# A change to a kernel

A Trainium2 kernel in raw Bass. Each change is traced through the code before it is run; then its result is given, and at the end why.

## The inputs

The reference program's inputs, by name, type and shape:

~~~text
x: float32 [2, 1024, 256]
cond_1024: float32 [2, 256]
L0_attn_Wq: float32 [256, 256]
L0_attn_Wk: float32 [256, 256]
L0_attn_Wv: float32 [256, 256]
L0_attn_conv_q: float32 [256, 4]
L0_attn_conv_k: float32 [256, 4]
L0_attn_conv_v: float32 [256, 4]
L0_attn_Wb: float32 [256, 4]
L0_attn_fir_s: float32 [256, 3]
L0_attn_fir_m: float32 [256, 15]
L0_attn_fir_l: float32 [256, 64]
L0_attn_gW1: float32 [5376, 512]
L0_attn_gb1: float32 [512]
L0_attn_gW2: float32 [512, 20]
L0_attn_gb2: float32 [20]
L0_attn_log_tau: float32 [4]
L0_attn_eps_logit: float32 [4, 5]
L0_attn_norm_w: float32 [64]
L0_attn_Wo: float32 [256, 256]
L0_cond2_W: float32 [256, 512]
L0_cond2_b: float32 [256]
L0_cond2_alpha: float32 [256]
L0_ffn_gate_w: float32 [8, 256]
L0_ffn_gate_b: float32 [8]
L0_ffn_w1: float32 [8, 1024, 256]
L0_ffn_b1: float32 [8, 1024]
L0_ffn_w2: float32 [8, 256, 1024]
L0_ffn_b2: float32 [8, 256]
~~~

## The kernel

This version passes the check below. Parts that the changes do not touch are left out, as marked.

~~~python
# ... lines 1 to 5 stand in the diff
F32 = mybir.dt.float32
ALU = mybir.AluOpType
ACT = mybir.ActivationFunctionType
AX = mybir.AxisListType
P = 128
B, T, D = 2, 1024, 256
C = D // P
J = C * B
H, DV = 4, 64
NP = 5
NS = 4
SUB = 4
DT = 0.001
PER_DT = float(np.float32(1) / np.float32(DT))
KQ = 4
FIR = (3, 15, 64)
FPAD = max(FIR)
CH = 64
# ... lines 24 to 26 left out
N = 512
# ... lines 28 to 30 left out
EARLY = 3
# ... lines 32 to 34 left out
def load_and_spike(nc, d, m):
    PARTS = 2
    TU = T // PARTS
    SU = TU * SUB
    UNITS = PARTS * J
    RING = J
    HALF = float(1.5 * 2 ** 23)
    I16 = mybir.dt.int16
    with ExitStack() as own:
        sb = lambda n, s, t=F32: own.enter_context(nc.sbuf_tensor("spike_" + n, s, t))
# ... lines 45 to 54 stand in the diff
        spikes = [sb(f"spikes{i}", [P, SU], I16) for i in range(RING)]
# ... lines 56 to 63 left out
        pick = sb("pick", [P, 2 * P])
        W_TILES = NS * NP * H * DV // P
        W_CHUNK = 5
        CHUNKS = W_TILES // W_CHUNK
# ... lines 68 to 81 stand in the diff
        block = own.enter_context(nc.Block())
# ... lines 83 to 95 stand in the diff
                nc.gpsimd.memset(count[i][:, 0:2], 0.0).then_inc(edge_set, 1)
                nc.gpsimd.memset(over[i][:, 0:2], 0.0).then_inc(edge_set, 1)
            nc.gpsimd.memset(low[:], -(1.0 - 2.0 ** -24)).then_inc(edge_set, 1)
# ... lines 99 to 109 stand in the diff
            def widen(u):
                i = u % RING
                act.wait_ge(rated, u + 1)
# ... lines 113 to 125 stand in the diff
                act.wait_ge(scanned2, u + 1)
                nc.scalar.activation(over[i][:, 2:], volt[i][:], ACT.Identity, bias=mid_up[:]).then_inc(flagged, 1)
            def emit(u):
                part, j = divmod(u, J)
                act.wait_ge(corrected, u + 1)
                nc.scalar.activation(m.hs[:, j, part * TU:(part + 1) * TU],
# ... lines 132 to 154 left out
            act.wait_ge(w_used, CHUNKS)
            nc.scalar.copy(m.w1s[:], w_bank[:]).then_inc(w_used, 1)
            act.wait_ge(w_used, CHUNKS + 1)
# ... lines 158 to 164 stand in the diff
                    pair, a = divmod(ch * W_CHUNK + i, NS // 2)
                    at = P - 64 * a - pair
                    last = nc.tensor.matmul(w_bank[:], pick[:, at:at + P], wbuf[:, ch % 2, i, :],
                                            start=(ch == 0 and i == 0), stop=(ch == CHUNKS - 1 and i == W_CHUNK - 1))
                last.then_inc(w_used, 1)
            pe.wait_ge(checked, 2 * UNITS)
# ... lines 171 to 199 stand in the diff
                if u >= RING:
                    dve.wait_ge(spiked, u - RING + 1)
                nc.vector.tensor_tensor(spikes[i][:], count[i][:, 2:], count[i][:, 1:1 + SU],
                                        ALU.subtract).then_inc(counted, 1)
                dve.wait_ge(counted, u + 1)
                dve.wait_ge(spread, u + 1)
# ... lines 206 to 238 left out
            with dve.If(wrong > 0):
                nc.vector.tensor_copy(v, v0[:]).then_inc(exact, 1)
                with dve.Fori(0, T) as t:
                    for k in range(SUB):
                        at = t * (6 * SUB + 1) + (6 * k + 1)
# ... lines 244 to 254 left out
                        dve.wait_ge(exact, at + 5)
                        nc.vector.tensor_tensor(v, u, s, ALU.subtract).then_inc(exact, 1)
                    nc.vector.tensor_scalar(m.hs[:, :, bass.ds(t, 1)].rearrange("p j o -> p (j o)"), s, PER_DT, None,
                                            ALU.mult).then_inc(exact, 1)
            dve.wait_ge(joined, 4)
def project(nc, d, m):
# ... lines 261 to 295 stand in the diff
        @block.sync
# ... lines 297 to 309 stand in the diff
            def sums(u):
                i = u // J
                pe.wait_ge(sq_ready, u + 2)
                for x in (u, u + 1):
                    for n in range(HALVES):
                        at = (x % 2 * HALVES + n) * 32
# ... lines 316 to 318 left out
            def betas(tiles):
                for a in tiles:
                    b, i = divmod(a, TILES)
                    for k in range(C):
                        last = nc.tensor.matmul(pb[0][:, a * H:(a + 1) * H], m.hs[:, k * B + b, i * P:(i + 1) * P],
# ... lines 324 to 333 stand in the diff
                for n in range(HALVES):
                    for k in range(C):
                        last = nc.tensor.matmul(pj[u % 2][:, n * N:(n + 1) * N], w[:, i, k, c * P:(c + 1) * P],
                                                m.hs[:, k * B + b, n * N:(n + 1) * N],
# ... lines 338 to 345 stand in the diff
                if u in SPREAD_AT:
                    for g in range(*SPREAD_AT[u]):
                        which = g // GROUPS
                        if g == 0:
# ... lines 350 to 358 stand in the diff
            nc.gpsimd.memset(pre[:, :, 0:KQ - 1], 0.0).then_inc(padded, 1)
            nc.gpsimd.memset(m.v[:, :, 0:FPAD], 0.0).then_inc(padded, 1)
            pool.wait_ge(padded, 2)
        @block.scalar
        def _(act):
            def silu(u):
                i, j = UNITS[u]
                act.wait_ge(conv_ready, u + 1)
                nc.scalar.activation(dst[i](j), y[:, u % 2, :], ACT.Silu).then_inc(silu_ready, 1)
                if u < NORMED:
                    if u >= 2:
# ... lines 370 to 376 stand in the diff
                act.wait_ge(proj_ready, u + 1)
# ... lines 378 to 387 stand in the diff
                    which = ROOT_AT.index(u)
                    act.wait_ge(sum_ready, 2 * which + 2)
# ... lines 390 to 396 stand in the diff
                        for half in range(2):
                            to = m.beta[e * DV:(e + 1) * DV].rearrange("p (i h) (c b) -> p i h c b", h=2, b=B)
                            nc.scalar.activation(to[:, :, half], by_head[half * DV:(half + 1) * DV, :, :, :, e],
                                                 ACT.Sigmoid).then_inc(beta_ready, 1)
            silu(len(UNITS) - 1)
# ... lines 402 to 414 stand in the diff
                    nc.vector.scalar_tensor_tensor(out, pre[:, u % 2, k:k + T], wc[:, i, c, k:k + 1], out,
                                                   ALU.mult, ALU.add).then_inc(conv_step if k < KQ - 1 else conv_ready, 1)
                if u in ROOT_AT:
                    which = ROOT_AT.index(u)
                    dve.wait_ge(root_ready, which + 1)
                    nc.vector.reciprocal(rn[which][:], nrm[:]).then_inc(rn_ready, 1)
                if u in SPREAD_AT:
                    for g in range(*SPREAD_AT[u]):
# ... lines 423 to 429 stand in the diff
    WINDOWS = B * CHUNKS
    G = 4
    PER = N // P
    STEP = PER * G
    STEPS = D // STEP
    RING = 3
    S_TAPS = FIR[0]
    with ExitStack() as own:
        sb = lambda n, s: own.enter_context(nc.sbuf_tensor("fir_" + n, s, F32))
        sem = lambda n: m.middle.enter_context(nc.semaphore("fir_" + n))
# ... lines 440 to 444 left out
        v_bank, y_bank, z_bank, s_bank = (
            [own.enter_context(nc.psum_tensor(f"fir_{n}_bank{i}", [P, N], F32)) for i in range(2)] for n in "vyzs")
# ... lines 447 to 456 left out
        LONG_AT = (2, 1)
        block = own.enter_context(nc.Block())
        @block.sync
        def _(sp):
            sp.dma_start(taps[:], d.fir_s.rearrange("(c p) n -> p c n", p=P)).then_inc(taps_in, 16)
            for s in range(STEPS):
# ... lines 463 to 467 left out
                now = slice(s * STEP, (s + 1) * STEP)
# ... lines 469 to 482 left out
        def _(pe):
            for i in range(V_BANKS):
                if i >= 2:
                    pe.wait_ge(vt_ready, i - 1)
                for w in range(2 * i, 2 * i + 2):
                    b, t0 = w // CHUNKS, w % CHUNKS * CH
                    for c in range(C):
                        at = w % 2 * D + c * P
# ... lines 491 to 504 left out
            def turned(n):
# ... lines 506 to 512 left out
            def short_turned(i):
# ... lines 514 to 516 left out
                for a in range(2 * i, 2 * i + 2):
                    b, t0 = divmod(a * P, T)
                    for c in range(C):
                        at = a % 2 * D + c * P
# ... lines 521 to 548 left out
        def _(dve):
# ... lines 550 to 554 left out
            for k in range(1, S_TAPS):
                off = FPAD - S_TAPS + 1 + k
# ... lines 557 to 562 left out
            for n in range(STEPS):
                dve.wait_ge(z_psum, n + 1)
                for f in range(2):
                    for half in range(2):
                        to = m.path[half * CH:(half + 1) * CH, :, LONG_AT[f], n * STEP:(n + 1) * STEP]
                        z = z_bank[n % 2][f * CH:(f + 1) * CH].rearrange("p (r q i h) -> p i r q h", r=PER, q=G, h=2)
                        nc.vector.tensor_copy(to.rearrange("p i (r q) -> p i r q", q=G),
                                              z[:, :, :, :, half]).then_inc(z_ready, 1)
            dve.wait_ge(z_ready, 4 * STEPS)
def attend(nc, d, m):
    g = m.mix
    PH = NP * H
# ... lines 575 to 586 stand in the diff
        tmp = sb("mix_tmp", [P, 4, PH])
# ... lines 588 to 595 stand in the diff
        bank = lambda n: own.enter_context(nc.psum_tensor("delta_" + n, [P, N], F32))
        wide = lambda x: x[:, 0:J * CH].rearrange("p (j t) -> p j t", j=J)
# ... lines 598 to 612 stand in the diff
                                max(n - FROM + 1, 0) * EARLY_TILES // (CHUNKS - FROM))
        block = own.enter_context(nc.Block())
        @block.sync
        def _(sp):
            sp.dma_start(upto[:], d.c_upto).then_inc(upto_in, 16)
            sp.dma_start(raw_in[:, 0, 0:H], d.log_tau.partition_broadcast(P)).then_inc(g.small_in, 16)
# ... lines 619 to 626 left out
        def _(pool):
            for e in range(2):
                nc.gpsimd.memset(tt[blk(e, 1), :, 0:BLK], 0.0).then_inc(cleared, 1)
            pool.wait_ge(cleared, 2)
            nc.gpsimd.memset(g.st[:], 0.0).then_inc(g.st_set, 1)
# ... lines 632 to 674 stand in the diff
                for j in range(J):
                    for e in range(2):
                        last = nc.tensor.matmul(out[hd(e), j, :], lhs(e, j), rhs(e, j), start=(start and j == 0),
                                                stop=True, skip_group_check=True)
# ... lines 679 to 688 left out
            def rest_v(n):
                i, half = divmod(n, 2)
                for e in range(2):
                    v = m.path[hd(half), :, NP - 1, :].rearrange("p (b i) (c e v) -> p i e c b v", b=B, c=C, e=2)[:, i, e]
                    last = nc.tensor.matmul(r_bank[hd(e)].rearrange("p (c b) v -> p c b v", b=B), m.eye[hd(half), hd(half)], v,
                                            start=True, stop=True, skip_group_check=True)
                if n == 0:
                    last.then_inc(r_psum, 1)
            def rest_k(n):
                pe.wait_ge(state_ready, n)
                by_pair(r_bank, lambda e, j: m.k[hd(e), j, now(n)], lambda e, j: state[n % 2][hd(e), j, :], False, r_psum)
# ... lines 700 to 705 stand in the diff
                    pe.wait_ge(o_ready, 2 * n)
                    by_pair(o_bank, lambda e, j: m.q[hd(e), j, now(n)], lambda e, j: state[n % 2][hd(e), j, :], True, None)
# ... lines 708 to 723 left out
            for n in range(CHUNKS):
# ... lines 725 to 738 left out
                if n == HALF - 3:
                    mids(1)
                if n == HALF - 2:
                    lows(1)
        @block.scalar
# ... lines 744 to 752 stand in the diff
                for g in range(MIDS):
                    act.wait_ge(mid_psum, h * MIDS + g + 1)
                    for e in range(2):
                        nc.scalar.mul(mid[blk(e, 1), g * CJ // MIDS:(g + 1) * CJ // MIDS, :].rearrange("p x c -> p (x c)"),
                                      p_bank[g][blk(e, 1), :], -1.0).then_inc(mid_ready, 1)
            def low_out(h):
                for g in range(MIDS):
                    act.wait_ge(low_psum, h * MIDS + g + 1)
                    for e in range(2):
# ... lines 762 to 774 stand in the diff
            raw_out(0)
            raw_out(1)
            act.wait_ge(g.small, 2)
            nc.scalar.activation(tmp[:, 1, 0:H], tmp[:, 0, 0:H], ACT.Exp, scale=-1.0).then_inc(g.soft_exp, 1)
            act.wait_ge(g.soft_exp, 1)
            nc.scalar.activation(tmp[:, 2, 0:H], tmp[:, 1, 0:H], ACT.Ln, bias=m.ones[:, 0:1]).then_inc(g.soft_exp, 1)
            nc.scalar.activation(tmp[:, 3, :], raw_in[:, 1, :], ACT.Sigmoid).then_inc(g.soft_exp, 1)
# ... lines 782 to 787 stand in the diff
                nc.scalar.copy(rest[n % 2][:], r_bank).then_inc(rest_ready, 1)
# ... lines 789 to 791 left out
                nc.scalar.copy(us[n % 2][:], u_bank).then_inc(us_ready, 1)
# ... lines 793 to 796 left out
                for e in range(2):
                    to = m.path[hd(half), :, NP - 2, :].rearrange("p (b i) (c e v) -> p i e c b v", b=B, c=C, e=2)[:, i, e]
                    nc.scalar.mul(to, o_bank[hd(e)].rearrange("p (c b) v -> p c b v", b=B), -1.0).then_inc(o_ready, 1)
                for a in early(n):
                    square(a)
                if n == HALF - 3:
# ... lines 803 to 831 stand in the diff
                dve.wait_ge(set_, 2 * h + 2)
            def grow(h, q):
                left, w = BLK - 1 - q, q + 1
                more = grown[:, 0:left * w].rearrange("p (i c) -> p i c", c=w)
# ... lines 836 to 840 left out
                nc.vector.tensor_tensor(inv[:, q + 1:, 0:w], inv[:, q + 1:, 0:w], more, ALU.subtract).then_inc(inv_ready, 1)
            def send(h):
                dve.wait_ge(inv_ready, (h + 1) * (BLK - 1))
                nc.vector.tensor_tensor(inv[:], inv[:], beta[:].unsqueeze(1).broadcast_to([P, BLK, BLK]),
                                        ALU.mult).then_inc(inv_scaled, 1)
# ... lines 846 to 858 stand in the diff
                                        ALU.mult).then_inc(loc_ready, 1)
            def sums(a):
                at = lambda x: g.st[:, a, x:x + EARLY * H]
                by_head = lambda x: x.rearrange("q n (h v) -> q (n h) v", v=DV)
                nc.vector.tensor_reduce(at(0), by_head(m.path[:, a, 0:EARLY]), AX.X, ALU.add)
# ... lines 864 to 898 left out
            for n in range(1, CHUNKS):
# ... lines 900 to 907 left out
                    dve.wait_ge(g.st_set, 2)
# ... lines 909 to 915 stand in the diff
    PH = NP * H
    sb = lambda n, s: life.enter_context(nc.sbuf_tensor("mix_" + n, s, F32))
    sem = lambda n: m.whole.enter_context(nc.semaphore("mix_" + n))
    g.st = sb("st", [P, B * T // P, P])
    g.w1h = sb("w1h", [P, C, HF])
    g.itau = sb("itau", [P, PH])
    g.eps = sb("eps", [P, PH])
    g.keep = sb("keep", [P, PH])
    g.small_in, g.w1h_in, g.w1s_scaled, g.b1_in, g.st_set, g.small, g.soft_exp, g.sq_ready, g.sums = map(sem, (
        "small_in", "w1h_in", "w1s_scaled", "b1_in", "st_set", "small", "soft_exp", "early_sq", "early_sums"))
    m.mix = g
def mix(nc, d, m):
    TILES = N // P
    CHUNKS = B * T // N
    PH = NP * H
    g = m.mix
    with ExitStack() as own:
        sb = lambda n, s: own.enter_context(nc.sbuf_tensor("mix_" + n, s, F32))
        sem = lambda n: m.whole.enter_context(nc.semaphore("mix_" + n))
        sq = sb("path_sq", [P, 2, NP, D])
# ... lines 936 to 942 left out
        top = sb("top", [P, TILES * H])
# ... lines 944 to 985 left out
        def _(act):
            def square(a):
                if a >= 2:
                    act.wait_ge(s.sq_sums, a - 1)
                now = late(a)
# ... lines 991 to 1000 left out
            def norm(n):
                act.wait_ge(s.sq_sums, TILES * (n + 1))
                st = g.st[:, n * TILES:(n + 1) * TILES]
# ... lines 1004 to 1091 left out
        def _(dve):
            def sums(a):
                now = late(a)
                at = lambda x: g.st[:, a, x:x + PH].rearrange("q (p h) -> q p h", h=H)[:, now.start:]
# ... lines 1096 to 1179 left out
def recur(nc, d, m):
    SWEEPS, TOL = 7, 1.6e-5
    HALVES = T // N
    UNITS = B * HALVES * C
    ALL = SWEEPS * UNITS
    with ExitStack() as own:
        sb = lambda n, s: own.enter_context(nc.sbuf_tensor("recur_" + n, s, F32))
        sem = lambda n: m.whole.enter_context(nc.semaphore("recur_" + n))
# ... lines 1188 to 1210 left out
        RING = 4
# ... lines 1212 to 1221 left out
        def at(u):
            b, t0, c = unit(u)
            return state[u // UNITS % 2][:, c * B + b, 1 + t0:1 + t0 + N]
# ... lines 1225 to 1416 left out
def experts(nc, d, m, out):
# ... lines 1418 to 1420 left out
    with ExitStack() as own:
        sb = lambda n, s: own.enter_context(nc.sbuf_tensor("moe_" + n, s, F32))
        sem = lambda n: m.whole.enter_context(nc.semaphore("moe_" + n))
# ... lines 1424 to 1430 left out
        before = sb("before", [P, P])
# ... lines 1432 to 1434 left out
        line = sb("line", [P, P])
        token = sb("token", [P, TILES])
        lg = sb("x_lg", [P, TILES, E])
        top = sb("x_top", [P, TILES])
# ... lines 1439 to 1455 left out
        RING = 4
        row = sb("row", [P, RING, D])
# ... lines 1458 to 1472 left out
        x_in = [sem(f"x_in{i}") for i in range(2)]
# ... lines 1474 to 1729 left out
def constants():
    eye = np.eye(P, dtype=np.float32)
    i = np.arange(P)
    row, col = i[:, None], i[None, :]
    upto = -(row[:, 0:1] % CH <= col[0:1, 0:CH]).astype(np.float32)
    pick = np.zeros((P, 2 * P), np.float32)
    pick[0:DV, P] = 1
    pick[DV:P, P + 32] = 1
    heads = np.zeros((P, 2, 32), np.float32)
    spread = np.zeros((P, 2 * J, P), np.float32)
# ... lines 1740 to 1753 left out
def bands(taps):
    k = taps.shape[1]
    at = np.arange(P)[:, None] - CH - np.arange(CH)[None, :] + k - 1
    inside = (at >= 0) & (at < k)
    return np.where(inside, taps[:, np.clip(at, 0, k - 1)], np.float32(0)).transpose(1, 0, 2)
def layer_kernel(nc, ins, out):
    d = namedtuple("Inputs", ins)(**ins)
    with ExitStack() as ctx:
        def sb(name, shape, life=ctx):
            return life.enter_context(nc.sbuf_tensor(name, shape, F32))
# ... lines 1764 to 1772 left out
        m.xT = sb("xT", [P, J, T])
        consts_in = ctx.enter_context(nc.semaphore("consts_in"))
# ... lines 1775 to 1780 stand in the diff
                    sp.dma_start(m.eye[:], d.c_eye).then_inc(consts_in, 16)
# ... lines 1782 to 1788 left out
# ... lines 1789 to 1795 stand in the diff
                m.beta = sb("beta", [P, CHUNKS, J], delta)
# ... lines 1797 to 1840 left out
~~~

## The check

Each version is built for the chip and then run in the instruction-level simulator with its race detector on. The run must end, and the outputs must be finite and agree with the reference within bounds. A version can fail by a data race, a semaphore race, a deadlock, NaN or inf, wrong values, a read of memory that it has not written, or a refusal by the build. The simulator fills memory that was never written with NaN and refuses most reads of bytes that still belong to an earlier tile.

## Change 1, to the kernel above

~~~diff
--- before.py
+++ after.py
@@ -1,5 +1,6 @@
 from collections import namedtuple
 from contextlib import ExitStack
+import math
 import numpy as np
 import concourse.bass as bass
 from concourse import mybir
@@ -45,10 +46,10 @@
         sem = lambda n: m.early.enter_context(nc.semaphore("spike_" + n))
         v0 = sb("v0", [P, J])
         v_start = sb("v_start", [P, J])
-        rate1 = [sb(f"rate1_{i}", [P, TU]) for i in range(2)]
+        rate1 = [m.mix.w1h[:, i] for i in range(2)]
         rate4 = [sb(f"rate4_{i}", [P, TU]) for i in range(2)]
         rate = [sb(f"rate{i}", [P, SU]) for i in range(RING)]
-        line = [sb(f"line{i}", [P, SUB, TU]) for i in range(2)]
+        line = [sb(f"line{i}", [P, TU, SUB]) for i in range(2)]
         volt = [sb(f"volt{i}", [P, SU]) for i in range(RING)]
         count = [sb(f"count{i}", [P, 2 + SU], I16) for i in range(RING)]
         over = [sb(f"over{i}", [P, 2 + SU], I16) for i in range(RING)]
@@ -68,14 +69,15 @@
         wbuf = sb("wbuf", [P, 2, W_CHUNK, HF])
         w_bank = own.enter_context(nc.psum_tensor("w_bank", [P, HF], F32))
         bad_sum = own.enter_context(nc.psum_tensor("bad_sum", [P, 2 * UNITS], F32))
-        (x_in, edge_set, w_used, started, rated, rated4, spread, summed, lined, rounded,
+        (v_in, pick_in, next_in, edge_set, w_used, started, rated, rated4, spread, summed, lined, rounded,
          counted, scanned2, flagged, recounted, corrected, scanned3, checked, spiked, joined,
          exact) = map(sem, (
-             "x_in", "edge_set", "w_used", "started", "rated", "rated4", "spread", "summed",
+             "v_in", "pick_in", "next_in", "edge_set", "w_used", "started", "rated", "rated4", "spread", "summed",
              "lined", "rounded", "counted", "scanned2", "flagged", "recounted", "corrected", "scanned3", "checked",
              "spiked", "joined", "exact"))
         w_in = [sem(f"gate_w_in{i}") for i in range(2)]
-        m.done_with = [x_in, edge_set, w_used, started, rated, rated4, spread, summed, lined, rounded, counted, scanned2,
+        x_in = [sem(f"x_in{j}") for j in range(J)]
+        m.done_with = [*x_in, v_in, pick_in, next_in, edge_set, w_used, started, rated, rated4, spread, summed, lined, rounded, counted, scanned2,
                        flagged, recounted, corrected, scanned3, checked, spiked, joined, exact, *w_in]
         w_stat = d.gW1[D:, :].rearrange("(k p) n -> p k n", p=P)
         x_of = lambda u: m.xT[:, u % J, u // J * TU:(u // J + 1) * TU]
@@ -83,13 +85,21 @@
         @block.sync
         def _(sp):
             for c in range(C):
-                sp.dma_start(m.xT[:, c * B:(c + 1) * B, :], d.xT[c * P:(c + 1) * P]).then_inc(x_in, 16)
-                sp.dma_start(v0[:, c * B:(c + 1) * B], d.condT[c * P:(c + 1) * P]).then_inc(x_in, 16)
-            sp.dma_start(pick[:], d.c_pick).then_inc(x_in, 16)
+                sp.dma_start(v0[:, c * B:(c + 1) * B], d.condT[c * P:(c + 1) * P]).then_inc(v_in, 16)
+            for j in range(J):
+                c, b = divmod(j, B)
+                sp.dma_start(m.xT[:, j, :], d.xT[c * P:(c + 1) * P, b]).then_inc(x_in[j], 16)
+            sp.dma_start(pick[:], d.c_pick).then_inc(pick_in, 16)
             for ch in range(CHUNKS):
                 if ch >= 2:
                     sp.wait_ge(w_used, ch - 1)
                 sp.dma_start(wbuf[:, ch % 2], w_stat[:, ch * W_CHUNK:(ch + 1) * W_CHUNK, :]).then_inc(w_in[ch % 2], 16)
+            for i, (a, cw) in enumerate(((d.Wq, d.conv_q), (d.Wk, d.conv_k), (d.Wv, d.conv_v))):
+                sp.dma_start(m.w_qkv[:, i], a.rearrange("(c p) n -> p c n", p=P)).then_inc(next_in, 16)
+                sp.dma_start(m.w_conv[:, i], cw.rearrange("(c p) n -> p c n", p=P)).then_inc(next_in, 16)
+            sp.dma_start(m.w_beta, d.Wb.rearrange("(c p) n -> p c n", p=P)).then_inc(next_in, 16)
+            sp.dma_start(m.heads, d.c_heads).then_inc(next_in, 16)
+            sp.wait_ge(next_in, 8 * 16)
         @block.gpsimd
         def _(pool):
             for i in range(RING):
@@ -99,11 +109,19 @@
             nc.gpsimd.memset(mid[:], -0.5).then_inc(edge_set, 1)
             nc.gpsimd.memset(mid_up[:], -0.5 + 2.0 ** -24).then_inc(edge_set, 1)
             pool.wait_ge(edge_set, 2 * RING + 3)
+            for u in range(UNITS):
+                i = u % 2
+                pool.wait_ge(rated, u + 1)
+                pool.wait_ge(summed, u + 1)
+                for k in range(SUB - 2, -1, -1):
+                    nc.gpsimd.tensor_tensor(line[i][:, :, k], line[i][:, :, k + 1], rate1[i], ALU.subtract).then_inc(lined, 1)
+                    pool.wait_ge(lined, (SUB - 1) * u + SUB - 1 - k)
         @block.scalar
         def _(act):
             act.wait_ge(edge_set, 2 * RING + 3)
-            act.wait_ge(x_in, 5 * 16)
             def slope(u):
+                if u < J:
+                    act.wait_ge(x_in[u], 16)
                 if u >= 2:
                     act.wait_ge(summed, u - 1)
                 nc.scalar.activation(rate4[u % 2][:], x_of(u), ACT.Relu, scale=float(SUB * DT)).then_inc(rated4, 1)
@@ -113,13 +131,13 @@
                 if u >= RING:
                     act.wait_ge(scanned3, u - RING + 1)
                 nc.scalar.copy(rate[i][:].rearrange("p (t s) -> p t s", s=SUB),
-                               rate1[u % 2][:].unsqueeze(2).broadcast_to([P, TU, SUB])).then_inc(spread, 1)
+                               rate1[u % 2].unsqueeze(2).broadcast_to([P, TU, SUB])).then_inc(spread, 1)
             def first_count(u):
                 i = u % RING
-                act.wait_ge(lined, u + 1)
+                act.wait_ge(lined, (SUB - 1) * (u + 1))
                 if u >= RING:
                     act.wait_ge(corrected, u - RING + 1)
-                nc.scalar.activation(count[i][:, 2:].rearrange("p (t s) -> p s t", s=SUB), line[u % 2][:], ACT.Relu,
+                nc.scalar.activation(count[i][:, 2:], line[u % 2][:].rearrange("p t s -> p (t s)"), ACT.Relu,
                                      bias=mid[:]).then_inc(rounded, 1)
             def flag(u):
                 i = u % RING
@@ -158,7 +176,7 @@
             act.wait_ge(spiked, UNITS)
         @block.tensor
         def _(pe):
-            pe.wait_ge(x_in, 5 * 16)
+            pe.wait_ge(pick_in, 16)
             for ch in range(CHUNKS):
                 pe.wait_ge(w_in[ch % 2], 16 * (ch // 2 + 1))
                 for i in range(W_CHUNK):
@@ -171,29 +189,26 @@
             nc.tensor.matmul(bad_sum[:], m.ones[:], bad[:], start=True, stop=True).then_inc(joined, 1)
         @block.vector
         def _(dve):
-            dve.wait_ge(x_in, 5 * 16)
+            dve.wait_ge(v_in, C * 16)
             dve.wait_ge(edge_set, 2 * RING + 3)
             nc.vector.tensor_copy(v_start[:], v0[:]).then_inc(started, 1)
             dve.wait_ge(started, 1)
             def lines(u):
                 part, j = divmod(u, J)
                 i = u % 2
+                if u < J:
+                    dve.wait_ge(x_in[u], 16)
                 if u >= 2:
                     dve.wait_ge(spread, u - 1)
+                    dve.wait_ge(lined, (SUB - 1) * (u - 1))
                 if part:
                     dve.wait_ge(started, u - RING + 2)
-                nc.vector.tensor_scalar(rate1[i][:], x_of(u), 0.0, DT, ALU.max, ALU.mult).then_inc(rated, 1)
+                nc.vector.tensor_scalar(rate1[i], x_of(u), 0.0, DT, ALU.max, ALU.mult).then_inc(rated, 1)
                 dve.wait_ge(rated4, u + 1)
                 if u >= 2:
                     dve.wait_ge(rounded, u - 1)
-                nc.vector.tensor_tensor_scan(line[i][:, SUB - 1, :], rate4[i][:], rate4[i][:], v_start[:, j:j + 1],
+                nc.vector.tensor_tensor_scan(line[i][:, :, SUB - 1], rate4[i][:], rate4[i][:], v_start[:, j:j + 1],
                                              ALU.add, ALU.bypass).then_inc(summed, 1)
-                dve.wait_ge(rated, u + 1)
-                dve.wait_ge(summed, u + 1)
-                for k in range(SUB - 1):
-                    last = nc.vector.scalar_tensor_tensor(line[i][:, k, :], rate1[i][:], float(k + 1 - SUB),
-                                                          line[i][:, SUB - 1, :], ALU.mult, ALU.add)
-                last.then_inc(lined, 1)
             def second_scan(u):
                 i, j = u % RING, u % J
                 dve.wait_ge(rounded, u + 1)
@@ -261,35 +276,35 @@
     with ExitStack() as own:
         sb = lambda n, s: own.enter_context(nc.sbuf_tensor("proj_" + n, s, F32))
         sem = lambda n: m.middle.enter_context(nc.semaphore("proj_" + n))
-        w = sb("wqkv", [P, 3, C, D])
-        wc = sb("wconv", [P, 3, C, KQ])
-        wb4 = sb("wb4", [P, C, H])
+        w, wc, wb4, heads = m.w_qkv, m.w_conv, m.w_beta, m.heads
         pre = sb("pre", [P, 2, KQ - 1 + T])
         y = sb("y", [P, 2, T])
         sq = sb("sq", [P, 2, T])
         HALVES = T // N
         GROUPS = J * HALVES
-        heads = sb("heads", [P, 2, 32])
-        spread = m.mix.st[:].rearrange("p a n -> p (a n)")[:, 0:GROUPS * P].rearrange("p (g n) -> p g n", n=P)
+        spread = m.mix.w1h[:].rearrange("p c n -> p (c n)").rearrange("p (g n) -> p g n", n=P)
         nrm = sb("nrm", [P, N])
         rn = [sb(f"rn{i}", [P, N]) for i in range(2)]
         pj = [own.enter_context(nc.psum_tensor(f"pj{i}", [P, T], F32)) for i in range(2)]
         ps = [own.enter_context(nc.psum_tensor(f"ps{i}", [P, N], F32)) for i in range(2)]
         pb = [own.enter_context(nc.psum_tensor(f"pb{i}", [P, N], F32)) for i in range(2)]
-        (wk_in, w_in, small_in, spread_in, padded, proj_ready, pre_ready, tap_ready, conv_step, conv_ready, silu_ready,
+        (spread_in, padded, proj_ready, pre_ready, first_tap, tap_ready, conv_step, conv_ready, silu_ready,
          sq_ready, sum_ready, root_ready, rn_ready, spread_psum, unit_ready, beta_psum, beta_ready) = map(sem, (
-             "wk_in", "w_in", "small_in", "spread_in", "padded", "proj_ready", "pre_ready", "tap", "conv_step", "conv_ready",
+             "spread_in", "padded", "proj_ready", "pre_ready", "first_tap", "tap", "conv_step", "conv_ready",
              "silu_ready", "sq_ready", "sum_ready", "root_ready", "rn_ready", "spread_psum", "unit_ready", "beta_psum",
              "beta_ready"))
-        m.done_in_project = [wk_in, w_in, small_in, spread_in, padded, proj_ready, pre_ready, tap_ready, conv_step, conv_ready,
+        m.done_in_project = [spread_in, padded, proj_ready, pre_ready, first_tap, tap_ready, conv_step, conv_ready,
                              silu_ready, sq_ready, sum_ready, root_ready, rn_ready, spread_psum, unit_ready, beta_psum,
                              beta_ready]
         UNITS = [(i, j) for i in (1, 0, 2) for j in range(J)]
         LENGTHS = (m.k, m.q)
         NORMED = 2 * J
         TILES = T // P
-        ROOT_AT = (6, 9)
-        SPREAD_AT = {7: (0, 4), 8: (4, 8), 10: (8, 12), 11: (12, 16)}
+        ROOT_AT = (5, 9)
+        SPREAD_AT = {7: (0, 3), 8: (3, 6), 9: (6, 8), 10: (8, 12), 11: (12, 16)}
+        TAPS_FROM = 2 * J
+        room = lambda g: (pb[0], pb[1], ps[0])[g % 3] if g < GROUPS else (pb[0], pb[1], ps[0], ps[1])[g % 4]
+        again = lambda g: g - 3 if g < GROUPS else {8: 6, 9: 7, 10: 5}.get(g, g - 4)
         BETA_AT = {u: range((u - 1) * B * TILES // 6, u * B * TILES // 6) for u in range(1, 7)}
         dst = [lambda j: m.q[:, j, :], lambda j: m.k[:, j, :], lambda j: m.v[:, j, FPAD:]]
         block = own.enter_context(nc.Block())
@@ -297,13 +312,6 @@
         def _(sp):
             for x in m.done_with:
                 sp.sem_clear(x)
-            sp.dma_start(w[:, 1], d.Wk.rearrange("(c p) n -> p c n", p=P)).then_inc(wk_in, 16)
-            for i, cw in enumerate((d.conv_q, d.conv_k, d.conv_v)):
-                sp.dma_start(wc[:, i], cw.rearrange("(c p) n -> p c n", p=P)).then_inc(small_in, 16)
-            sp.dma_start(wb4[:], d.Wb.rearrange("(c p) n -> p c n", p=P)).then_inc(small_in, 16)
-            sp.dma_start(heads[:], d.c_heads).then_inc(small_in, 16)
-            sp.dma_start(w[:, 0], d.Wq.rearrange("(c p) n -> p c n", p=P)).then_inc(w_in, 16)
-            sp.dma_start(w[:, 2], d.Wv.rearrange("(c p) n -> p c n", p=P)).then_inc(w_in, 16)
             sp.dma_start(spread, d.c_spread).then_inc(spread_in, 16)
         @block.tensor
         def _(pe):
@@ -324,10 +332,6 @@
                                                 wb4[:, k, :], start=(k == 0), stop=(k == C - 1))
                 last.then_inc(beta_psum, 1)
             for u, (i, j) in enumerate(UNITS):
-                if u == 0:
-                    pe.wait_ge(wk_in, 16)
-                if u == J:
-                    pe.wait_ge(w_in, 32)
                 if u >= 2:
                     pe.wait_ge(pre_ready, u - 1)
                 c, b = divmod(j, B)
@@ -338,8 +342,6 @@
                                                 start=(k == 0), stop=(k == C - 1))
                 last.then_inc(proj_ready, 1)
                 if u in BETA_AT:
-                    if u == 1:
-                        pe.wait_ge(small_in, 5 * 16)
                     betas(BETA_AT[u])
                 if u in (3, 5, 7, 9):
                     sums(u - 3)
@@ -350,9 +352,9 @@
                             pe.wait_ge(spread_in, 16)
                             pe.wait_ge(beta_ready, 4)
                         pe.wait_ge(rn_ready, which + 1)
-                        if g >= 2:
-                            pe.wait_ge(unit_ready, g - 1)
-                        nc.tensor.matmul(pb[g % 2][:], spread[:, g % GROUPS, :], rn[which][:], start=True,
+                        if again(g) >= 0:
+                            pe.wait_ge(unit_ready, again(g) + 1)
+                        nc.tensor.matmul(room(g)[:], spread[:, g % GROUPS, :], rn[which][:], start=True,
                                          stop=True).then_inc(spread_psum, 1)
         @block.gpsimd
         def _(pool):
@@ -370,7 +372,6 @@
                         act.wait_ge(sum_ready, u // 2)
                     act.wait_ge(silu_ready, u + 1)
                     nc.scalar.activation(sq[:, u % 2, :], dst[i](j), ACT.Square).then_inc(sq_ready, 1)
-            act.wait_ge(small_in, 5 * 16)
             act.wait_ge(padded, 1)
             for u, (i, j) in enumerate(UNITS):
                 c = j // B
@@ -378,10 +379,10 @@
                 if u >= 2:
                     act.wait_ge(conv_ready, u - 1)
                 nc.scalar.copy(pre[:, u % 2, KQ - 1:], pj[u % 2][:]).then_inc(pre_ready, 1)
-                act.wait_ge(pre_ready, u + 1)
-                if u >= 2:
+                if u >= TAPS_FROM:
+                    act.wait_ge(pre_ready, u + 1)
                     act.wait_ge(silu_ready, u - 1)
-                nc.scalar.activation(y[:, u % 2, :], pre[:, u % 2, 0:T], ACT.Copy, scale=wc[:, i, c, 0:1]).then_inc(tap_ready, 1)
+                    nc.scalar.activation(y[:, u % 2, :], pre[:, u % 2, 0:T], ACT.Copy, scale=wc[:, i, c, 0:1]).then_inc(tap_ready, 1)
                 if u:
                     silu(u - 1)
                 if u in ROOT_AT:
@@ -390,7 +391,7 @@
                     if which:
                         act.wait_ge(rn_ready, 1)
                     nc.scalar.activation(nrm[:], ps[which][:], ACT.Sqrt, bias=m.eps6[:]).then_inc(root_ready, 1)
-                if u == 6:
+                if u == 7:
                     act.wait_ge(beta_psum, len(BETA_AT))
                     by_head = pb[0][:, 0:B * TILES * H].rearrange("p (b i c e) -> p i c b e", b=B, i=TILES, c=C)
                     for e in range(2):
@@ -402,13 +403,18 @@
             act.wait_ge(silu_ready, len(UNITS))
         @block.vector
         def _(dve):
-            dve.wait_ge(small_in, 5 * 16)
             dve.wait_ge(padded, 1)
             for u, (i, j) in enumerate(UNITS):
                 c = j // B
                 out = y[:, u % 2, :]
                 dve.wait_ge(pre_ready, u + 1)
-                dve.wait_ge(tap_ready, u + 1)
+                if u < TAPS_FROM:
+                    if u >= 2:
+                        dve.wait_ge(silu_ready, u - 1)
+                    nc.vector.tensor_scalar(out, pre[:, u % 2, 0:T], wc[:, i, c, 0:1], None, ALU.mult).then_inc(first_tap, 1)
+                    dve.wait_ge(first_tap, u + 1)
+                else:
+                    dve.wait_ge(tap_ready, u + 1 - TAPS_FROM)
                 for k in range(1, KQ):
                     if k > 1:
                         dve.wait_ge(conv_step, (KQ - 2) * u + k - 1)
@@ -423,7 +429,7 @@
                         which, at = divmod(g, GROUPS)
                         dve.wait_ge(spread_psum, g + 1)
                         x = LENGTHS[which][:, at // HALVES, at % HALVES * N:(at % HALVES + 1) * N]
-                        nc.vector.tensor_tensor(x, x, pb[g % 2][:], ALU.mult).then_inc(unit_ready, 1)
+                        nc.vector.tensor_tensor(x, x, room(g)[:], ALU.mult).then_inc(unit_ready, 1)
             dve.wait_ge(unit_ready, 2 * GROUPS)
 def fir(nc, d, m):
     TILES = B * T // P
@@ -575,12 +581,13 @@
     HALF = CHUNKS // 2
     CJ = HALF * J
     BLK = CH // 2
-    PER = N // CH
+    PER = N // BLK
     with ExitStack() as own:
         sb = lambda n, s: own.enter_context(nc.sbuf_tensor("delta_" + n, s, F32))
         sem = lambda n: m.whole.enter_context(nc.semaphore("delta_" + n))
         upto = sb("upto", [P, CH])
-        raw = [sb(f"raw{h}", [P, CJ, CH]) for h in range(2)]
+        raw = [sb(f"raw{h}", [P, 2, CJ, BLK]) for h in range(2)]
+        diag, off = ([x[:, i] for x in raw] for i in range(2))
         below = g.w1h[:].rearrange("p c n -> p (c n)").rearrange("p (i q) -> p i q", q=BLK)
         inv = sb("inv", [P, BLK, BLK])
         raw_in = sb("temperature", [P, 2, PH])
@@ -588,8 +595,9 @@
         grown = sb("grown", [P, BLK * BLK // 2])
         beta = sb("beta_blk", [P, BLK])
         top = sb("top", [P, CJ, BLK])
+        turned = sb("turned", [P, CJ, BLK])
         mid = sb("mid", [P, CJ, BLK])
-        sq = raw[0][:].rearrange("p x t -> p (x t)")[:, 0:2 * EARLY * D].rearrange("p (i n v) -> p i n v", i=2, n=EARLY)
+        sq = raw[0][:].rearrange("p a x t -> p (a x t)")[:, 0:2 * EARLY * D].rearrange("p (i n v) -> p i n v", i=2, n=EARLY)
         tt = m.xT[:].rearrange("p j t -> p (j t)").rearrange("p (x i) -> p x i", i=CH)
         loc, kt, rest, us, state = ([sb(f"{n}{i}", [P, J, CH]) for i in range(2)]
                                     for n in ("loc", "kt", "rest", "us", "state"))
@@ -598,15 +606,15 @@
         p_bank = [bank(f"p_bank{i}") for i in range(2)]
         k_bank, l_bank, r_bank, u_bank, s_bank, o_bank = (
             wide(bank(n)) for n in ("k_bank", "l_bank", "r_bank", "u_bank", "s_bank", "o_bank"))
-        (upto_in, cleared, raw_psum, raw_ready, moved, scaled, set_, grown_ready, inv_ready, inv_scaled, tt_ready,
+        (upto_in, cleared, raw_psum, diag_ready, turned_ready, raw_ready, moved, scaled, set_, grown_ready, inv_ready, inv_scaled, tt_ready,
          top_ready, mid_psum, mid_ready, low_psum, low_ready, k_psum, kt_ready, l_psum, loc_ready, r_psum, rest_ready,
          u_psum, us_ready, s_psum, state_ready, o_psum, o_ready) = map(sem, (
-             "upto_in", "cleared", "raw_psum", "raw_ready", "moved", "scaled", "set", "grown", "inv", "inv_scaled",
+             "upto_in", "cleared", "raw_psum", "diag", "turned", "raw_ready", "moved", "scaled", "set", "grown", "inv", "inv_scaled",
              "tt", "top", "mid_psum", "mid", "low_psum", "low", "k_psum", "kt", "l_psum", "loc", "r_psum", "rest",
              "u_psum", "us", "s_psum", "state", "o_psum", "o"))
         hd = lambda e: slice(e * CH, (e + 1) * CH)
         blk = lambda e, x: slice(e * CH + x * BLK, e * CH + (x + 1) * BLK)
-        RAWS = CJ // PER
+        RAWS = CJ * BLK // N
         MIDS = CJ * BLK // N
         FROM = 5
         early = lambda n: range(max(n - FROM, 0) * EARLY_TILES // (CHUNKS - FROM),
@@ -632,43 +640,54 @@
             pool.wait_ge(g.st_set, 1)
             nc.gpsimd.memset(g.st[:, :, 31:32], 1.0).then_inc(g.st_set, 1)
             pool.wait_ge(g.st_set, 2)
+            for h in range(2):
+                pool.wait_ge(turned_ready, h + 1)
+                for x in range(2):
+                    nc.gpsimd.tensor_copy(tt[blk(1, x), h * CJ:(h + 1) * CJ, x * BLK:(x + 1) * BLK],
+                                          turned[blk(1, x)]).then_inc(tt_ready, 1)
         @block.tensor
         def _(pe):
             now = lambda n: slice(n * CH, (n + 1) * CH)
             def raws(h):
-                for g in range(RAWS):
-                    use = h * RAWS + g
-                    if use >= 2:
-                        pe.wait_ge(raw_ready, use - 1)
+                def product(to, use, row, col):
                     for x in range(PER):
                         n, j = divmod(use * PER + x, J)
                         for e in range(2):
-                            kk = m.k[hd(e), j, now(n)]
-                            last = nc.tensor.matmul(p_bank[g % 2][hd(e), x * CH:(x + 1) * CH], kk, kk, start=(x == 0),
-                                                    stop=True, skip_group_check=True)
-                    last.then_inc(raw_psum, 1)
+                            side = lambda b: m.k[hd(e), j, n * CH + b * BLK:n * CH + (b + 1) * BLK]
+                            last = nc.tensor.matmul(to[blk(e, row), x * BLK:(x + 1) * BLK], side(row), side(col),
+                                                    start=(x == 0), stop=True, skip_group_check=True)
+                    return last
+                for g in range(RAWS):
+                    use = h * RAWS + g
+                    if use:
+                        pe.wait_ge(diag_ready, use)
+                    product(p_bank[0], use, 0, 0)
+                    product(p_bank[0], use, 1, 1).then_inc(raw_psum, 1)
+                    if use:
+                        pe.wait_ge(raw_ready, 2 * use)
+                    product(p_bank[1], use, 0, 1).then_inc(raw_psum, 1)
             def mids(h):
-                pe.wait_ge(top_ready, 2 * h + 2)
-                pe.wait_ge(raw_ready, 2 * RAWS)
+                pe.wait_ge(top_ready, h + 1)
+                pe.wait_ge(raw_ready, 2 * 2 * RAWS)
                 if h:
                     pe.wait_ge(low_ready, 2 * MIDS)
                 for g in range(MIDS):
                     for x in range(CJ // MIDS):
                         cj = g * CJ // MIDS + x
                         for e in range(2):
-                            last = nc.tensor.matmul(p_bank[g][blk(e, 1), x * BLK:(x + 1) * BLK], raw[h][blk(e, 0), cj, BLK:],
+                            last = nc.tensor.matmul(p_bank[g][blk(e, 1), x * BLK:(x + 1) * BLK], off[h][blk(e, 0), cj, :],
                                                     top[blk(e, 0), cj, :], start=(x == 0), stop=True,
                                                     skip_group_check=True)
                     last.then_inc(mid_psum, 1)
             def lows(h):
-                pe.wait_ge(tt_ready, 4 * h + 4)
+                pe.wait_ge(turned_ready, h + 1)
                 for g in range(MIDS):
                     pe.wait_ge(mid_ready, 2 * (h * MIDS + g) + 2)
                     for x in range(CJ // MIDS):
                         cj = g * CJ // MIDS + x
                         for e in range(2):
                             last = nc.tensor.matmul(p_bank[g][blk(e, 0), x * BLK:(x + 1) * BLK], mid[blk(e, 1), cj, :],
-                                                    tt[blk(e, 1), h * CJ + cj, BLK:], start=(x == 0), stop=True,
+                                                    turned[blk(e, 1), cj, :], start=(x == 0), stop=True,
                                                     skip_group_check=True)
                     last.then_inc(low_psum, 1)
             def by_pair(out, lhs, rhs, start, done):
@@ -700,6 +719,7 @@
             def change(n):
                 pe.wait_ge(rest_ready, n + 1)
                 pe.wait_ge(low_ready, 2 * MIDS * (n // HALF + 1))
+                pe.wait_ge(tt_ready, 4 * (n // HALF + 1))
                 by_pair(u_bank, lambda e, j: tt[hd(e), n * J + j, :], lambda e, j: rest[n % 2][hd(e), j, :], True, u_psum)
             def output_state(n):
                 if n:
@@ -744,9 +764,13 @@
         def _(act):
             def raw_out(h):
                 for g in range(RAWS):
-                    act.wait_ge(raw_psum, h * RAWS + g + 1)
-                    nc.scalar.copy(raw[h][:, g * PER:(g + 1) * PER, :].rearrange("p x t -> p (x t)"),
-                                   p_bank[g % 2][:]).then_inc(raw_ready, 1)
+                    now = slice(g * PER, (g + 1) * PER)
+                    act.wait_ge(raw_psum, 2 * (h * RAWS + g) + 1)
+                    nc.scalar.copy(diag[h][:, now, :].rearrange("p x t -> p (x t)"), p_bank[0][:]).then_inc(diag_ready, 1)
+                    act.wait_ge(raw_psum, 2 * (h * RAWS + g) + 2)
+                    for e in range(2):
+                        nc.scalar.copy(off[h][blk(e, 0), now, :].rearrange("p x t -> p (x t)"),
+                                       p_bank[1][blk(e, 0), :]).then_inc(raw_ready, 1)
             def mid_out(h):
                 if h:
                     act.wait_ge(low_psum, MIDS)
@@ -762,13 +786,20 @@
                         at = h * CJ + g * CJ // MIDS
                         nc.scalar.copy(tt[blk(e, 0), at:at + CJ // MIDS, BLK:],
                                        p_bank[g][blk(e, 0), :].rearrange("p (x i) -> p x i", i=BLK)).then_inc(low_ready, 1)
+            def tt_out(h):
+                act.wait_ge(turned_ready, h + 1)
+                if h == 0:
+                    act.wait_ge(cleared, 2)
+                for x in range(2):
+                    nc.scalar.copy(tt[blk(0, x), h * CJ:(h + 1) * CJ, x * BLK:(x + 1) * BLK],
+                                   turned[blk(0, x)]).then_inc(tt_ready, 1)
             def kt_out(n):
                 act.wait_ge(k_psum, n + 1)
                 nc.scalar.mul(kt[n % 2][:], k_bank, -1.0).then_inc(kt_ready, 1)
             def square(a):
                 if a == 0:
                     act.wait_ge(mid_psum, MIDS)
-                    act.wait_ge(moved, 4)
+                    act.wait_ge(moved, 1)
                 if a >= 2:
                     act.wait_ge(g.sums, a - 1)
                 nc.scalar.activation(sq[:, a % 2], m.path[:, a, 0:EARLY], ACT.Square).then_inc(g.sq_ready, 1)
@@ -782,6 +813,7 @@
             kt_out(0)
             mid_out(0)
             low_out(0)
+            tt_out(0)
             for n in range(CHUNKS):
                 i, half = divmod(n, 2)
                 act.wait_ge(r_psum, n + 1)
@@ -803,29 +835,26 @@
                     mid_out(1)
                 if n == HALF - 2:
                     low_out(1)
+                    tt_out(1)
             act.wait_ge(o_ready, 2 * CHUNKS)
         @block.vector
         def _(dve):
             dve.wait_ge(upto_in, 16)
             GROW = 2 * (BLK - 1)
             def fetch(h):
-                dve.wait_ge(raw_ready, RAWS * (h + 1))
+                dve.wait_ge(diag_ready, RAWS * (h + 1))
                 if h:
                     dve.wait_ge(inv_scaled, 1)
-                for e in range(2):
-                    for x in range(2):
-                        nc.vector.transpose(below[blk(e, x)].rearrange("p i q -> p i q"),
-                                            raw[h][blk(e, x), :, x * BLK:(x + 1) * BLK].rearrange("p n i -> p i n")
-                                            ).then_inc(moved, 1)
+                nc.vector.transpose(below, diag[h].rearrange("p n i -> p i n")).then_inc(moved, 1)
                 nc.vector.transpose(beta[:], m.beta[:, h * HALF:(h + 1) * HALF, :].rearrange("p n j -> p (n j)")
                                     ).then_inc(moved, 1)
                 if h:
-                    dve.wait_ge(tt_ready, 4)
-                    dve.wait_ge(top_ready, 2)
+                    dve.wait_ge(turned_ready, 1)
+                    dve.wait_ge(top_ready, 1)
                 nc.vector.memset(inv[:], 0.0).then_inc(set_, 1)
                 dve.wait_ge(set_, 2 * h + 1)
                 nc.vector.memset(inv[:].rearrange("p i c -> p (i c)")[:, ::BLK + 1], 1.0).then_inc(set_, 1)
-                dve.wait_ge(moved, 5 * (h + 1))
+                dve.wait_ge(moved, 2 * (h + 1))
                 nc.vector.tensor_tensor(below[:], below[:], beta[:].unsqueeze(2).broadcast_to([P, BLK, BLK]),
                                         ALU.mult).then_inc(scaled, 1)
                 dve.wait_ge(scaled, h + 1)
@@ -846,13 +875,11 @@
                 dve.wait_ge(inv_scaled, h + 1)
                 if h:
                     dve.wait_ge(mid_psum, MIDS)
-                for e in range(2):
-                    nc.vector.transpose(top[blk(e, 0)].rearrange("p n c -> p c n"),
-                                        inv[blk(e, 0)].rearrange("p r c -> p c r")).then_inc(top_ready, 1)
-                for e in range(2):
-                    for x in range(2):
-                        nc.vector.transpose(tt[blk(e, x), h * CJ:(h + 1) * CJ, x * BLK:(x + 1) * BLK].rearrange("p n r -> p r n"),
-                                            inv[blk(e, x)]).then_inc(tt_ready, 1)
+                nc.vector.transpose(top[:].rearrange("p n c -> p c n"), inv[:].rearrange("p r c -> p c r")).then_inc(top_ready, 1)
+                if h:
+                    dve.wait_ge(low_psum, MIDS)
+                    dve.wait_ge(tt_ready, 4)
+                nc.vector.transpose(turned[:].rearrange("p n r -> p r n"), inv[:]).then_inc(turned_ready, 1)
             def local(n):
                 dve.wait_ge(l_psum, n + 1)
                 nc.vector.tensor_tensor(loc[n % 2][:], l_bank, upto[:].unsqueeze(1).broadcast_to([P, J, CH]),
@@ -909,7 +936,7 @@
                 for a in early(n):
                     sums(a)
             dve.wait_ge(loc_ready, CHUNKS)
-            dve.wait_ge(tt_ready, 8)
+            dve.wait_ge(turned_ready, 2)
             dve.wait_ge(g.sums, EARLY_TILES)
 def mix_room(nc, m, life):
     g = Shared()
@@ -1775,6 +1802,17 @@
         with ExitStack() as attn:
             m.w1s = sb("w1s", [P, HF], attn)
             m.hs = sb("hs", [P, J, T], attn)
+            mix_room(nc, m, attn)
+            room = m.mix.st[:].rearrange("p a n -> p (a n)")
+            at = lambda start, *shape: (room[:, start:start + math.prod(shape)], start + math.prod(shape))
+            m.w_qkv, end = at(0, 3, C, D)
+            m.w_conv, end = at(end, 3, C, KQ)
+            m.w_beta, end = at(end, C, H)
+            m.heads, end = at(end, 2, 32)
+            m.w_qkv = m.w_qkv.rearrange("p (i c n) -> p i c n", i=3, c=C)
+            m.w_conv = m.w_conv.rearrange("p (i c n) -> p i c n", i=3, c=C)
+            m.w_beta = m.w_beta.rearrange("p (c n) -> p c n", c=C)
+            m.heads = m.heads.rearrange("p (r n) -> p r n", r=2)
             with nc.Block() as block:
                 @block.sync
                 def _(sp):
@@ -1789,7 +1827,6 @@
             load_and_spike(nc, d, m)
             m.path = sb("path", [P, B * T // P, NP, D], attn)
             m.v = m.path[:].rearrange("p a n v -> p (a n v)")[:, 0:J * (FPAD + T)].rearrange("p (j t) -> p j t", j=J)
-            mix_room(nc, m, attn)
             with ExitStack() as delta:
                 m.q = sb("q", [P, J, T], delta)
                 m.k = sb("k", [P, J, T], delta)
~~~

### Trace

**1. Hunks in order.**
- `math` imported. `rate1` becomes `m.mix.w1h[:, i]`; `line` becomes [P, TU, SUB].
- Spike semaphores: `x_in` becomes four, plus `v_in`, `pick_in`, `next_in`. SP loads the project weights.
- Pool makes the three lower line planes; waits on `lined` become multiples of 3. Waits on `x_in` are split.
- Project: weights live in `m.mix.st`, `spread` in `w1h`; `first_tap` is added; `ROOT_AT` and `SPREAD_AT` change; `room` and `again` are new.
- Attend: `raw` splits into `diag` and `off`; `turned`, `diag_ready` and `turned_ready` are new; `tt` is filled by ACT and Pool.
- Layer: `mix_room` moves ahead of the spike phase, and `st` is carved.

**2. Carving and aliases.** `below` needs 32·32 = 1024 floats of `w1h` and `spread` needs 8·128 = 1024, so HF = 512 = TU and `w1h[:, i]` fits `rate1`. `st` has 16·128 = 2048 floats. The carve is 1536, then 24 (1560), 8 (1568) and 64 (1632). Inside. `spread` is loaded over `rate1` in the next block; `st` is memset in `attend`, after the weights' last use.

**3. Spike loads.** `next_in` gets 3·2+1+1 = 8 DMAs, and `sp.wait_ge(next_in, 8 * 16)` holds the block's end, so project may drop `wk_in`, `w_in` and `small_in`. `v_in` is awaited at C·16 = 32, its full total. Each `x_in[j]` has one DMA, and both `slope(u)` and `lines(u)` wait for it when u<4; units 4..7 reuse rows already present. PE needs only `pick`, held by `pick_in`. All new names are in `m.done_with`.

**4. Pool subtraction.** Unit 0: waits `rated` 1, `summed` 1; k=2 then waits `lined` 1, k=1 waits 2, k=0 waits 3. Unit 5 runs 16, 17, 18; unit 7 ends at 24. `first_count(u)` waits 3(u+1). Can DVE overwrite `rate1[i]` too soon? `dve.wait_ge(lined, (SUB - 1) * (u - 1))` at u=2 wants 3, which is unit 0 complete, and `spread` covers ACT. The line buffer is protected by `rounded` u-1 before the scan. The values are now rounded step by step, but they only feed a first count, followed by correction, checking and the `dve.If(wrong > 0)` path. All operands are SBUF, so Pool may take them. The flattened (t s) order equals the old count layout.

**5. Project taps.** At u=2 DVE waits `silu_ready` 1, so y[0] is free, writes the tap, and waits `first_tap` 3. At u=8 ACT waits `silu_ready` 7 and increments tap to 1, and DVE waits u+1-8 = 1. At u=11 it is 4 of 4. `pre` is rewritten only after `conv_ready` u-1, which follows the DVE tap.

**6. Early root.** Could u=5 deadlock? PE at u=5 projects, then `sums(2)` needs `sq_ready` 4, from `silu(3)` at ACT u=4. ACT at u=5 needs `sum_ready` 2 in `silu(4)` and at the root; both are met. DVE then inverts. At u=7 PE runs `sums(4)` (squares up to 5, from ACT u=6) before g=0, which waits `beta_ready` 4; ACT u=7 reaches the sigmoids after `silu(6)`, whose `sum_ready` 3 is already given. At u=9, `sums(6)` precedes g=6, so root 1 has its 4.

**7. PSUM rotation.** g=0,1,2 use pb0, pb1, ps0; ps0 was read by the first Sqrt, and `rn_ready` 1 follows it. g=3..7 wait for g-3. g=8 is pb0, last used by 6; g=9 is pb1, by 7; g=10 is ps0, by 5; g=11 is ps1, read by the second Sqrt before `rn_ready` 2. g=12..15 repeat 8..11. Each matches `again`. DVE consumes 0-2, 3-5, 6-7, so g=7 (waiting for 5 products) is served by u=8's pass.

**8. Raw products.** CJ=32, PER=16, RAWS=2, four uses of 16 blocks. p_bank[0] gets quadrants 0,2 and then 1,3; each `start` falls on x==0 in its own quadrant, and the Trainium skill's PSUM page clears bits per bank × quadrant, so no partial result is lost. Use 1 waits `diag_ready` 1 for bank 0 and `raw_ready` 2 for bank 1. `mids` waits for 8 = 4·2. Is the last `diag` read of p_bank[0] covered, being on another semaphore? It precedes the `off` copies on ACT, whose queue the same skill's TensorE page calls strict FIFO; the previous `last.then_inc(lined, 1)` also relied on in-order completion. `off` is written and read only on blk(e,0).

**9. Whole-tile transposes.** The VectorE page gives independently transposed 32×32 blocks, so one 128-partition call equals the four old ones; the `beta` transpose already works so. `moved` is 2 per half, awaited at 2(h+1). `sq` takes 1536 of 2048 floats of raw[0], after `moved` 1 (diag read) and `mid_psum` 2 (off read).

**10. Two incrementers of `tt_ready`.** ACT adds 2 and Pool 2 per half. Could half 1's increments satisfy the wait for 4? They need `turned_ready` 2, which DVE issues only after its own wait for `tt_ready` 4. So 4 always means half 0 complete, and 8 everything. Reuse of `turned` also waits `low_psum` 2; `inv` waits `turned_ready` 1 and `top_ready` 1. Destinations in `tt` are disjoint from the cleared quarter and from `low_out`. ACT runs `tt_out(0)` ahead of its chunk loop, so `send(1)` can be served; its exact call site is not printed.

**11. Space.** In attend, bytes per partition: xT 16384, w1s 2048, hs 16384, mix 12528, path 81920, q and k 32768, m.beta 256, giving 162288. Adding upto 256, raw 16384, inv 4096, temperature 160, tmp 320, grown 2048, beta 128, top, turned and mid 12288, and five pairs 10240 gives 208208. `ones` and `eye`, if [P, P], bring 209232, below about 212,800. In the spike phase the printed buffers reach about 205 KB with these constants; lines 56 to 63 are left out, so the total stays open, with about 7.9 KB spare.

**12. Weighing.** No traced access lacks an ordering line. The riskiest new one is the rewrite of `turned` and the shared `tt_ready`, closed by `dve.wait_ge(tt_ready, 4)` before the second transpose. The remaining doubt is unseen space and call sites. The forecast is a pass.

Verdict before the run: it passes the check (chance of passing: 80 in 100).

### Result

The version passed the check. It also gave the right result on a Trainium2 chip.

## Why change 1 passed

A near version failed with a semaphore race:

~~~text
SemaphoreRace: Activation (I-952) increments semaphore 142:proj_tap from 8 to 9 and is not ordered after DVE (I-1058)'s wait for it >= 8, which can be met by DVE (I-1056) (incremented it to 8) and also by this update: on hardware the wait may pass after either.
~~~

From that version to this one:

~~~diff
--- before.py
+++ after.py
@@ -289,10 +289,10 @@
         ps = [own.enter_context(nc.psum_tensor(f"ps{i}", [P, N], F32)) for i in range(2)]
         pb = [own.enter_context(nc.psum_tensor(f"pb{i}", [P, N], F32)) for i in range(2)]
-        (spread_in, padded, proj_ready, pre_ready, tap_ready, conv_step, conv_ready, silu_ready,
+        (spread_in, padded, proj_ready, pre_ready, first_tap, tap_ready, conv_step, conv_ready, silu_ready,
          sq_ready, sum_ready, root_ready, rn_ready, spread_psum, unit_ready, beta_psum, beta_ready) = map(sem, (
-             "spread_in", "padded", "proj_ready", "pre_ready", "tap", "conv_step", "conv_ready",
+             "spread_in", "padded", "proj_ready", "pre_ready", "first_tap", "tap", "conv_step", "conv_ready",
              "silu_ready", "sq_ready", "sum_ready", "root_ready", "rn_ready", "spread_psum", "unit_ready", "beta_psum",
              "beta_ready"))
-        m.done_in_project = [spread_in, padded, proj_ready, pre_ready, tap_ready, conv_step, conv_ready,
+        m.done_in_project = [spread_in, padded, proj_ready, pre_ready, first_tap, tap_ready, conv_step, conv_ready,
                              silu_ready, sq_ready, sum_ready, root_ready, rn_ready, spread_psum, unit_ready, beta_psum,
                              beta_ready]
@@ -412,6 +412,8 @@
                     if u >= 2:
                         dve.wait_ge(silu_ready, u - 1)
-                    nc.vector.tensor_scalar(out, pre[:, u % 2, 0:T], wc[:, i, c, 0:1], None, ALU.mult).then_inc(tap_ready, 1)
-                dve.wait_ge(tap_ready, u + 1)
+                    nc.vector.tensor_scalar(out, pre[:, u % 2, 0:T], wc[:, i, c, 0:1], None, ALU.mult).then_inc(first_tap, 1)
+                    dve.wait_ge(first_tap, u + 1)
+                else:
+                    dve.wait_ge(tap_ready, u + 1 - TAPS_FROM)
                 for k in range(1, KQ):
                     if k > 1:
~~~

The easiest place to break was the handover of the first tap at u=8, where the producer changes from DVE to ACT. In the near version both engines incremented `tap_ready`, and DVE waited with `dve.wait_ge(tap_ready, u + 1)`.

At u=7 DVE waits for 8. ACT's tap for u=8 is held only by `proj_ready` 9, `conv_ready` 7, `pre_ready` 9 and `silu_ready` 7. All of these can be reached without DVE having passed its wait at u=7: `conv_ready` 7 covers units 0 to 6 only. ACT's increment could therefore supply the eighth count while DVE's own tap into y[1] was unfinished. The message names this: Activation I-952 raises `proj_tap` from 8 to 9, unordered after DVE I-1058's wait for >= 8.

Here DVE alone increments `first_tap` and waits `first_tap` u+1, reaching 8 at u=7. ACT alone increments `tap_ready`, and DVE waits u+1-TAPS_FROM, 1 to 4. ACT's count cannot meet a wait for DVE's tap. The deciding rule lies behind the message: an increment that a wait did not count but that could also satisfy it must be ordered after that wait or after the increments that the wait counted. The version passed the simulator and was right on the chip.

The trace in hindsight. The forecast was right. Step 5 decided the critical place: its counts, `first_tap` 3 at u=2, tap 1 at u=8 and "4 of 4" at u=11, recount correctly. It did not ask why two semaphores are needed, so the near fault stayed unnamed. Step 10 asked the shared-incrementer question for `tt_ready`, and its answer also covers PE's wait for 4 in `change(n)`: half 1's increments need `turned_ready` 2, which DVE gives only after `tt_ready` has reached 4, so they cannot supply any of the first four counts. Step 10 rested on the unprinted site of `send(1)`, and step 11 on lines 56 to 63 and an assumed [P, P] shape for `ones` and `eye`. The pass settles that the build finds room and that the checker finds no race there.

To carry over. When part of a loop's work moves to another engine that keeps incrementing the same semaphore, check at the changeover unit that the new engine's first increment is ordered after the old engine's last wait or after the increments which that wait counts, or that each producer has its own semaphore and count.
